# A change to a kernel

A Trainium2 kernel in raw Bass. Each change is traced through the code before it is run; then its result is given, and at the end why.

## The inputs

From the reference program:

~~~python
kernel_name = 'mk_gnn_ffn_d2_gnn_r8_9b8248'
~~~

The reference program's inputs, by name, type and shape:

~~~text
x: float32 [6250, 256]
src: int32 [100000]
dst: int32 [100000]
edge_attr_128: float32 [100000, 128]
L0_gnn_W: float32 [256, 8, 32]
L0_gnn_att_src: float32 [8, 32]
L0_gnn_att_dst: float32 [8, 32]
L0_gnn_bias: float32 [256]
L0_ffn_gamma: float32 [256]
L0_ffn_beta: float32 [256]
L0_ffn_Wr: float32 [256, 8]
L0_ffn_br: float32 [8]
L0_ffn_W1: float32 [8, 256, 512]
L0_ffn_b1: float32 [8, 512]
L0_ffn_W2: float32 [8, 512, 256]
L0_ffn_b2: float32 [8, 256]
L1_gnn_W_edge: float32 [128, 256]
L1_gnn_b_edge: float32 [256]
L1_gnn_W1: float32 [256, 256]
L1_gnn_b1: float32 [256]
L1_gnn_W2: float32 [256, 256]
L1_gnn_b2: float32 [256]
L1_gnn_eps: float32 []
L1_gnn_gamma: float32 [256]
L1_gnn_beta: float32 [256]
L1_ffn_router_w1: float32 [256, 128]
L1_ffn_router_b1: float32 [128]
L1_ffn_router_w2: float32 [128, 6]
L1_ffn_router_b2: float32 [6]
L1_ffn_expert_w1: float32 [6, 256, 256]
L1_ffn_expert_b1: float32 [6, 256]
L1_ffn_expert_w2: float32 [6, 256, 256]
L1_ffn_expert_b2: float32 [6, 256]
L1_ffn_expert_w3: float32 [6, 256, 256]
L1_ffn_expert_b3: float32 [6, 256]
~~~

## The kernel

This version passes the check below. Parts that the changes do not touch are left out, as marked.

~~~python
import concourse.bass as bass
from concourse import mybir
from contextlib import ExitStack
fp32 = mybir.dt.float32
bf16 = mybir.dt.bfloat16
i32 = mybir.dt.int32
i16 = mybir.dt.int16
u32 = mybir.dt.uint32
ALU = mybir.AluOpType
ACT = mybir.ActivationFunctionType
AX = mybir.AxisListType
P = 128
N = 6250
D = 256
KD = D // P
E = 100000
HEADS = 8
HD = D // HEADS
# ... lines 19 to 22 left out
NT = -(-N // P)
FULL_T = N // P
TAIL = N - FULL_T * P
CB = 8
EB = CB * P
NB = -(-E // EB)
NCH = NB * CB
# ... lines 30 to 35 left out
HC = CB // 2
BQ = P // CB
# ... lines 38 to 46 left out
NA = NT + 1
XW = D + 2
REGION = NT * P + GN
HW = HD + 1
MSG = HEADS * HW
SC = 2 * CB
NS = NCH // SC
SLOTS = 4
# ... lines 55 to 59 left out
def new_semaphore(nc, mem, ctx, name):
    s = ctx.enter_context(nc.semaphore(name))
    mem.used.append(s)
    return s
def gather_semaphore(nc, mem, name):
    return mem.top.enter_context(nc.semaphore(name))
# ... lines 66 to 71 left out
    mem.used = []
def body_pairs(eng, mem, body):
    at = slice(body, body + 1) if isinstance(body, int) else bass.ds(body, 1)
# ... lines 75 to 78 left out
    before = eng.snap(further + body)
    return first, count, before, further
def two_pairs(nc, eng, mem, body):
    at = slice(body, body + 2) if isinstance(body, int) else bass.ds(body, 2)
# ... lines 83 to 90 left out
def phase_front(nc, mem, a):
    WN = MSG + HEADS
    XB, HB_ = 2, 2
    with ExitStack() as ctx:
        sb = lambda n, s, d=fp32: ctx.enter_context(nc.sbuf_tensor(f"fr_{n}", s, d))
        pb = lambda n, s: ctx.enter_context(nc.psum_tensor(f"fr_{n}", s, fp32))
        sem = lambda n: new_semaphore(nc, mem, ctx, f"fr_{n}")
        room = mem.acc[:, :, :].rearrange("p t f -> p (t f)")
# ... lines 99 to 123 left out
        Wh = lambda k: W[:, k, 0:MSG].rearrange("p (h w) -> p h w", w=HW)
# ... lines 125 to 148 left out
        block = ctx.enter_context(nc.Block(no_gpsimd_drain=True))
# ... lines 150 to 180 left out
        def _(sp):
# ... lines 182 to 187 left out
            def store(n):
                s = n % HB_
                sp.wait_ge(h_taken, (n + 1) * RT)
                sp.dma_start(mem.h_table[n * RT * P:(n + 1) * RT * P, :].rearrange("(t p) f -> p t f", p=P),
                             hs[:, s, :, 0:MSG]).then_inc(h_stored[s], 16)
            store(0)
            sp.wait_ge(step, 6)
            sp.dma_start(mem.reset_flat[0:1].unsqueeze(0), first_reset[:, :]).then_inc(stored, 16)
# ... lines 196 to 210 left out
            sp.dma_start(flat[:, :, :], mem.range_flat[:, :].unsqueeze(0)).then_inc(back, 16)
# ... lines 212 to 219 left out
            sp.dma_start(mem.flags[:, :, :].rearrange("o k w -> o (k w)"),
                         mem.flags_flat[:, :].rearrange("k w -> (k w)").unsqueeze(0)).then_inc(flags_in, 16)
# ... lines 222 to 225 left out
        def _(dve):
# ... lines 227 to 253 left out
            def take(n):
# ... lines 255 to 257 left out
                v.tensor_copy(mem.a_node[:, tiles, 0:HEADS],
                              hs[:, s, :, 0:MSG].rearrange("p t (h w) -> p t h w", w=HW)[:, :, :, HD])
                v.tensor_copy(mem.a_node[:, tiles, HEADS:2 * HEADS], hs[:, s, :, MSG:WN]).then_inc(a_taken, 1)
# ... lines 261 to 270 left out
            for k in range(KD):
                for w in range(2):
                    v.tensor_tensor(prod[:, k, w, :].rearrange("p (h d) -> p h d", d=HD), Wh(k)[:, :, 0:HD],
                                    att[:, w, :].rearrange("p (h d) -> p h d", d=HD), ALU.mult).then_inc(prods, 1)
            norms(0)
            dve.wait_ge(prods, 2 * KD)
            for k in range(KD):
                for w, of in enumerate((Wh(k)[:, :, HD], W[:, k, MSG:WN])):
                    v.tensor_reduce(of, prod[:, k, w, :].rearrange("p (h d) -> p h d", d=HD), AX.X, ALU.add).then_inc(w_ready, 1)
# ... lines 280 to 315 left out
            for w, op in ((0, ALU.min), (1, ALU.max)):
                ins = v.tensor_reduce(mm[:, w, :], ps_m[0:CQ, w, :].rearrange("q (b c) -> q b c", c=CB), AX.X, op)
# ... lines 318 to 331 left out
            for h in range(2):
                at = slice(h * HEADS // 2, (h + 1) * HEADS // 2)
                v.tensor_copy(chain_rows[:, 0, at, 1:SC], any_end[:, 0, 0:SC - 1].unsqueeze(1)
                              .to_broadcast([NS, HEADS // 2, SC - 1])).then_inc(ends_step, 1)
                v.tensor_copy(chain_rows[:, 1, at, 1:SC], any_end[:, 1, SC - 1:0:-1].unsqueeze(1)
                              .to_broadcast([NS, HEADS // 2, SC - 1])).then_inc(ends_step, 1)
# ... lines 338 to 352 left out
            batches = lambda t: t[:, :].rearrange("p (b c) -> p b c", c=CB)
# ... lines 354 to 359 left out
            v.tensor_tensor(batches(rel_i), batches(mem.dst_e), base_f[:, 0:NB].unsqueeze(2).to_broadcast([P, NB, CB]),
# ... lines 361 to 367 left out
            v.tensor_scalar(mem.in_next[:, :], past_f[:, 0:NB], p_col, None, ALU.is_gt).then_inc(windowed, 1)
            v.tensor_scalar(mem.in_first[:, :], past_f[:, 0:NB], p_col, None, ALU.is_le).then_inc(windowed, 1)
# ... lines 370 to 446 left out
        def _(act):
            for k in range(KD):
                act.dma_start(Wh(k)[:, :, 0:HD], a["L0_gnn_W"][k * P:(k + 1) * P, :, :]).then_inc(w_in, 16)
# ... lines 450 to 452 left out
            for raw, e in ((raw_src, a["src"]), (raw_dst, a["dst"])):
# ... lines 454 to 456 left out
                act.dma_start(raw[edge_rows:edge_rows + 1, CQ - 1, 0:E % P],
                              e[whole + edge_rows * P:E].unsqueeze(0)).then_inc(loaded, 16)
# ... lines 459 to 462 left out
            act.dma_start(raw_next[edge_rows:edge_rows + 1, CQ - 1, 0:E % P - 1],
                          a["dst"][whole + 1 + edge_rows * P:E].unsqueeze(0)).then_inc(loaded, 16)
# ... lines 465 to 505 left out
def tile_at(tensor, t, w=None):
    if isinstance(t, int):
        return tensor[:, t, :] if w is None else tensor[:, t, 0:w]
    ap = tensor[:, bass.ds(t, 1), :] if w is None else tensor[:, bass.ds(t, 1), 0:w]
    return ap.rearrange("p a f -> p (a f)")
def col(tensor, t):
    return tensor[:, t:t + 1] if isinstance(t, int) else tensor[:, bass.ds(t, 1)]
# ... lines 513 to 520 left out
def cols(tensor, at, n):
    return tensor[:, at:at + n] if isinstance(at, int) else tensor[:, bass.ds(at, n)]
def chunks(tensor, at, n):
    return tensor[:, at:at + n, :] if isinstance(at, int) else tensor[:, bass.ds(at, n), :]
def last_plus(n, b):
    return not isinstance(b, int) or b + n < NB
def gather_rows(pool, mem, msg, landed, k, j):
    c, s = k * SC + j, k % SLOTS
    pool.indirect_dma_start(msg[:, s, j, :], None, mem.h_table[:, :],
                            bass.IndirectOffsetOnAxis(ap=mem.src_idx[:, c:c + 1].bitcast(u32), axis=0)).then_inc(landed[s], 16)
def phase_node_scores(nc, mem, msg, landed):
    with ExitStack() as ctx:
        sb = lambda n, s, d=fp32: ctx.enter_context(nc.sbuf_tensor(f"ns_{n}", s, d))
        sem = lambda n: new_semaphore(nc, mem, ctx, f"ns_{n}")
        both = sb("both", [P, NT, 2 * HEADS])
# ... lines 536 to 545 left out
        ps = ctx.enter_context(nc.psum_tensor("ns_ps", [P, 2 * 512], fp32))
        ps_e = ctx.enter_context(nc.psum_tensor("ns_pse", [P, 512], fp32))
        ps_n = ctx.enter_context(nc.psum_tensor("ns_psn", [P, 512], fp32))
# ... lines 549 to 552 left out
        block = ctx.enter_context(nc.Block(no_gpsimd_drain=True))
# ... lines 554 to 561 left out
        def _(pool):
            for j in range(AHEAD):
                gather_rows(pool, mem, msg, landed, 0, j)
        @block.scalar
        def _(act):
            for t in range(0, NA, RT):
                n = min(RT, NA - t)
                nc.scalar.activation(mem.acc[:, t:t + n, :].rearrange("p t f -> p (t f)"),
                                     mem.zeros[:, 0:1].to_broadcast([P, n * MSG]), ACT.Copy).then_inc(cleared, 1)
            act.wait_ge(cleared, NR + 1)
        @block.vector
        def _(dve):
# ... lines 574 to 576 left out
            def body(b):
                for j in range(CB):
                    c = b * CB + j
                    nc.vector.tensor_copy(ends[:, 0, :], cols(mem.src_idx, c, 1).to_broadcast([P, P])).then_inc(ends_ready, 1)
                    nc.vector.tensor_copy(ends[:, 1, :], cols(mem.dst_e, c, 1).to_broadcast([P, P])).then_inc(ends_ready, 1)
# ... lines 582 to 584 left out
                    with dve.Fori(0, NT) as t:
                        q = c * NT + t
                        dve.wait_ge(ends_taken, 2 * c + 2)
                        nc.vector.tensor_scalar(inside[:, :], end_rows[:, 0, :], col(mem.node_id, t), None,
# ... lines 589 to 592 left out
                    nc.vector.tensor_copy(spread[:, :, :], a_src[:, :].unsqueeze(2).to_broadcast([P, HEADS, P]))\
# ... lines 594 to 596 left out
                    with dve.Fori(0, NT) as t:
                        q = c * NT + t
                        dve.wait_ge(taken, c + 1)
                        nc.vector.tensor_scalar(inside[:, :], end_rows[:, 1, :], col(mem.node_id, t), None,
# ... lines 601 to 604 left out
                        nc.vector.tensor_tensor(cand[:, :, :], rows[:, :, :],
                                                outside[:, :].unsqueeze(1).to_broadcast([P, HEADS, P]), ALU.add).then_inc(step, 1)
# ... lines 607 to 609 left out
                        nc.vector.tensor_tensor(tile_at(best_src, t), tile_at(best_src, t), best[:, :], ALU.max).then_inc(step, 1)
# ... lines 611 to 619 left out
            for k in range(PARTS):
                part = mem.parts[:, 0:NT, k * 2 * HEADS:(k + 1) * 2 * HEADS]
                nc.vector.tensor_copy(part, left).then_inc(split, 1)
                dve.wait_ge(split, 2 * k + 4)
                if k < PARTS - 1:
                    nc.vector.tensor_tensor(rest[:, k, :, :], left, part, ALU.subtract).then_inc(split, 1)
# ... lines 626 to 628 left out
        def _(pe):
            def body(b):
                for j in range(CB):
                    c = b * CB + j
# ... lines 633 to 636 left out
                    with pe.Fori(0, NT) as t:
                        pe.wait_ge(inside_ready, c * NT + t + 1)
                        nc.tensor.matmul(ps_n[:, 0:HEADS], inside[:, :], tile_at(mem.a_node, t)[:, 0:HEADS],
# ... lines 640 to 645 left out
def phase_attention(nc, mem, acc, msg, landed):
    LEAD = 3
    with ExitStack() as ctx:
        sb = lambda n, s, d=fp32: ctx.enter_context(nc.sbuf_tensor(f"at_{n}", s, d))
        sem = lambda n: new_semaphore(nc, mem, ctx, f"at_{n}")
        member = [sb(f"member{k}", [P, CB, P]) for k in range(3)]
        first_t = sb("first_t", [P, 2, EB], bf16)
        more_t = sb("more_t", [P, EB], bf16)
        apart = [sb(f"apart{p}", [P, CB, P], bf16) for p in range(2)]
        dst_row = sb("dst_row", [P, 2, EB], i16)
        zeros = sb("zeros", [P, P], bf16)
        first_parts = sb("first_parts", [P, 2, 2, PT], bf16)
        more_parts = sb("more_parts", [P, 2, PT], bf16)
        resets = sb("resets", [P, 2, 2, P])
        chain_reset = sb("chain_reset", [1, 2, 2 * P])
        of_dst = sb("of_dst", [P, 2, SC, 2 * HEADS])
        score, shift, above = sb("score", [P, HEADS, SC]), sb("shift", [P, HEADS, SC]), sb("above", [P, HEADS, SC])
        run_f, run_b, run_to, run_max = (sb(n, [P, P]) for n in ("run_f", "run_b", "run_to", "run_max"))
        carry_row, carry_col = sb("carry_row", [1, 2, HEADS, SC]), sb("carry_col", [P, 2])
        bound = sb("bound", [1, 2, HEADS])
        early, fall, scale, scale_1 = (sb(n, [1, HEADS]) for n in ("early", "fall", "scale", "scale_1"))
        ps_a = ctx.enter_context(nc.psum_tensor("at_ps", [P, 3, 512], fp32))
        ps_s = ctx.enter_context(nc.psum_tensor("at_pss", [P, 2, 512], fp32))
# ... lines 669 to 674 stand in the diff
        first_cut, more_cut = sem("first_cut"), sem("more_cut")
# ... lines 676 to 681 stand in the diff
        more_ready, more_summed, more_out = sem("more_ready"), sem("more_summed"), sem("more_out")
        slot_read = sem("slot_read")
        reset_in = [sem(f"reset_in{s}") for s in range(2)]
        chain_in = [sem(f"chain_in{s}") for s in range(2)]
        dst_in = [sem(f"dst_in{s}") for s in range(2)]
        CHAINED = 6
        turn = ps_t[:, 0:P]
        turn_back = ps_t[:, P:2 * P]
        cross = [ps_c[0:1, w * VW:w * VW + P] for w in range(2)]
        edge_of = [ps_c[0:1, w * VW + P:(w + 1) * VW] for w in range(2)]
# ... lines 692 to 697 stand in the diff
            rounds = (NS - LEAD - 1) // SLOTS
            with eng.Fori(0, rounds) as i:
                for s in range(SLOTS):
                    do(SLOTS * i + s, s, i)
            for k in range(rounds * SLOTS, NS):
                do(k, k % SLOTS, k // SLOTS)
        def later(n, k, s, i):
            return k + n, (s + n) % SLOTS, i + (s + n) // SLOTS
        def has(n, k):
            return not isinstance(k, int) or k + n < NS
# ... lines 708 to 710 left out
        def _(sp):
            for k in range(NS):
# ... lines 713 to 725 left out
                sp.dma_start(chain_reset[:, k % 2, :], mem.chain_flat[k, :].unsqueeze(0)).then_inc(chain_in[k % 2], 16)
        @block.gpsimd
        def _(pool):
            for k in range(NS):
                if k >= SLOTS:
                    pool.wait_ge(slot_read, k - SLOTS + 1)
                for j in range(AHEAD if k == 0 else 0, SC):
                    gather_rows(pool, mem, msg, landed, k, j)
        @block.vector
        def _(dve):
# ... lines 736 to 742 left out
            def mark(dst, b, r):
                return nc.vector.scalar_tensor_tensor(dst[:, :, :], mem.iota_row[:, :].unsqueeze(1).to_broadcast([P, CB, P]),
                                                      col(mem.neg_base, r),
                                                      cols(mem.key_e, b * CB, CB).unsqueeze(2).to_broadcast([P, CB, P]),
                                                      op0=ALU.subtract, op1=ALU.is_equal)
            def mark_t(k, p):
                dve.wait_ge(dst_in[p], 16 * k + 16)
                if not isinstance(k, int) or k > 0:
                    dve.wait_ge(first_spread, 2 * k + (p - 1))
                nc.vector.tensor_scalar(first_t[:, p, :], dst_row[:, p, :], col(mem.node_of, 2 * k + p), None,
                                        ALU.is_equal).then_inc(first_marked, 1)
            def mark_more_t(k, p, pair):
                _, count, further = pair
                with dve.If(count > 1):
                    with dve.Fori(1, count) as r:
                        dve.wait_ge(more_spread, further + r)
                        nc.vector.tensor_scalar(more_t[:, :], dst_row[:, p, :], col(mem.neg_base, r), col(mem.node_of, 2 * k + p),
                                                ALU.add, ALU.is_equal).then_inc(more_marked, 1)
            def take_spread(k, s):
                for p in range(2):
                    ins = nc.vector.tensor_reduce(of_dst[:, s % 2, p * CB:(p + 1) * CB, :],
                                                  ps_s[:, p, 0:CB * PT].rearrange("p (c k h) -> p c h k", c=CB, k=PARTS),
                                                  AX.X, ALU.add)
                ins.then_inc(taken, 1)
            def scores(k, s, i):
                dve.wait_ge(landed[s], 16 * SC * (i + 1))
                dve.wait_ge(taken, k + 1)
                if not isinstance(k, int) or k > 0:
# ... lines 771 to 789 left out
            def flag(k, w):
                return mem.flags[0:1, k, w:w + 1] if isinstance(k, int) else \
# ... lines 792 to 801 left out
                                               op0=ALU.add, op1=ALU.max).then_inc(chained, 1)
            def scan_edges(k, s, i):
                dve.wait_ge(carry_in, k + 1)
                nc.vector.tensor_tensor_scan(run_to[:, :], resets[:, s % 2, 0, :], turn, carry_col[:, 0:1],
                                             ALU.add, ALU.max).then_inc(scanned, 1)
                dve.wait_ge(scanned, 4 * k + 3)
                nc.vector.tensor_tensor_scan(run_max[:, ::-1], resets[:, s % 2, 1, ::-1], run_to[:, ::-1], carry_col[:, 1:2],
# ... lines 809 to 814 stand in the diff
                nc.vector.tensor_tensor(shift[:, :, :], score[:, :, :], above[:, :, :], ALU.subtract).then_inc(shifted, 1)
            def scale_less_one(k):
                dve.wait_ge(scale_in, k + 1)
                nc.vector.tensor_scalar(scale_1[:, :], scale[:, :], 1.0, None, ALU.subtract).then_inc(scale_ready, 1)
            def add_rows(bank, k, p, t):
                b = 2 * k + p
                nc.vector.scalar_tensor_tensor(tile_at(acc, t), ps_a[:, bank, 0:MSG], col(mem.in_first, b), tile_at(acc, t),
                                               op0=ALU.mult, op1=ALU.add)
                after = (t + 1).with_bounds(min_val=0, max_val=NA - 1)
                return nc.vector.scalar_tensor_tensor(tile_at(acc, after), ps_a[:, bank, 0:MSG], col(mem.in_next, b),
                                                      tile_at(acc, after), op0=ALU.mult, op1=ALU.add)
            def add_first(k, p, pairs):
                dve.wait_ge(first_out, 2 * k + p + 2)
                dve.wait_ge(first_summed, 2 * k + p + 3)
                if p == 0:
# ... lines 830 to 839 stand in the diff
                dve.wait_ge(first_out, 2 * k + 2)
                dve.wait_ge(more_out, further + 1)
                of_tile = tile_at(acc, first).rearrange("p (h w) -> p h w", w=HW)
                nc.vector.scalar_tensor_tensor(of_tile, ps_r[:, 0:HEADS].unsqueeze(2).to_broadcast([P, HEADS, HW]), 1.0, of_tile,
                                               op0=ALU.add, op1=ALU.mult).then_inc(rescaled, 1)
            def further_windows(k, p, pairs):
                first, count, further = pairs
                with dve.If(count > 1):
                    with dve.Fori(1, count) as r:
                        dve.wait_ge(first_out, 2 * k + 4)
                        dve.wait_ge(more_out, further + r)
                        mark(member[2], 2 * k + p, r).then_inc(more_ready, 1)
# ... lines 852 to 873 left out
            def body(k, s, i):
                nxt = later(1, k, s, i)
                pairs = two_pairs(nc, dve, mem, 2 * k)
                if has(1, k):
                    scores(*nxt)
                weigh(k, s, 0)
                if has(1, k):
                    scan_chunks(*nxt)
                if has(2, k):
                    take_spread(k + 2, (s + 2) % SLOTS)
                weigh(k, s, 1)
                if has(LEAD, k):
                    ahead = two_pairs(nc, dve, mem, 2 * k + 2 * LEAD)
                    mark_t(k + LEAD, 0)
                if has(1, k):
# ... lines 889 to 892 left out
                if has(1, k):
                    scan_edges(*nxt)
                weigh(k, s, 3)
                if has(LEAD, k):
                    mark_t(k + LEAD, 1)
                if has(1, k):
# ... lines 899 to 904 left out
                if has(LEAD, k):
# ... lines 906 to 909 left out
        def _(pe):
            pe.wait_ge(made, 2)
            def spread_scores(k, pairs, free=None):
# ... lines 913 to 916 left out
                for p in range(2):
                    pe.wait_ge(first_cut, 2 * k + (p + 1))
                    pe.wait_ge(first_marked, 2 * k + (p + 1))
                    for j in range(CB):
# ... lines 921 to 925 left out
                for p in range(2):
                    _, count, further = pairs[p]
                    with pe.If(count > 1):
                        with pe.Fori(1, count) as r:
                            pe.wait_ge(more_cut, further + r)
                            pe.wait_ge(more_marked, further + r)
                            for j in range(CB):
# ... lines 933 to 950 left out
                    ins = nc.tensor.matmul(ps_t[:, 2 * P + w:2 * P + w + 1], carry_row[:, w, :, :].rearrange("p h c -> p (h c)"),
                                           mem.ones[0:1, 0:1], start=True, stop=True)
                ins.then_inc(carried, 1)
            def turn_max(k):
                pe.wait_ge(scanned, 4 * k + 4)
                nc.tensor.transpose(turn_back, run_max[:, :], mem.ident[:, :]).then_inc(turned_back, 1)
            def spread_scale(k):
                pe.wait_ge(scale_ready, k + 1)
                pe.wait_ge(first_ready, 2 * k + 1)
                nc.tensor.matmul(ps_r[:, 0:HEADS], member[0][0:1, 0, :], scale_1[:, :], start=True, stop=True).then_inc(scale_spread, 1)
            def products(which, k, s, p, half):
                for j in range(half * HC, (half + 1) * HC):
                    c = p * CB + j
                    ins = nc.tensor.matmul(ps_a[:, which, 0:MSG], member[which][:, j, :], msg[:, s, c, :], start=(j == 0), stop=(j == CB - 1))
                return ins
            def first_half(k, s, p, half):
# ... lines 967 to 972 stand in the diff
                    ins.then_inc(first_summed, 1)
            def further_windows(k, s, p, pairs):
                _, count, further = pairs
                with pe.If(count > 1):
                    with pe.Fori(1, count) as r:
                        pe.wait_ge(more_ready, further + r)
# ... lines 979 to 987 left out
            def body(k, s, i):
                if has(1, k):
# ... lines 990 to 993 left out
                if has(1, k):
                    cross_chunks(k + 1)
                first_half(k, s, 0, 1)
                if has(1, k):
                    carry_columns(k + 1)
                if has(LEAD, k):
                    ahead = two_pairs(nc, pe, mem, 2 * k + 2 * LEAD)
                first_half(k, s, 1, 0)
                if has(1, k):
# ... lines 1003 to 1006 left out
                if has(LEAD, k):
# ... lines 1008 to 1010 left out
        def _(act):
            def cut(out, tile, k, p):
                b = 2 * k + p
                nc.scalar.activation(out[:, 0, :], tile_at(mem.parts, tile), ACT.Copy, scale=col(mem.in_first, b))
                return nc.scalar.activation(out[:, 1, :], tile_at(mem.parts, (tile + 1).with_bounds(min_val=0, max_val=NA - 1)),
                                            ACT.Copy, scale=col(mem.in_next, b))
            def cut_first(k, pairs):
                for p in range(2):
                    if not isinstance(k, int) or k > 0:
                        act.wait_ge(first_spread, 2 * k + (p - 1))
                    cut(first_parts[:, p, :, :], pairs[p][0], k, p).then_inc(first_cut, 1)
            def key_distance(k, p):
                b = 2 * k + p
                if not isinstance(k, int) or k > 0:
                    act.wait_ge(first_ready, b - 1)
                for j in range(CB):
                    ins = nc.scalar.activation(apart[p][:, j, :], mem.iota_row[:, :], ACT.Abs,
                                               bias=col(mem.key_e, b * CB + j), scale=-1.0)
                ins.then_inc(apart_ready, 1)
            def mark_first(k, p):
# ... lines 1031 to 1033 left out
                nc.scalar.activation(member[p][:, :, :], apart[p][:, :, :], ACT.Relu, bias=mem.ones[:, 0:1], scale=-1.0)\
# ... lines 1035 to 1040 left out
                            act.wait_ge(more_spread, further + r)
                            cut(more_parts, tile_of(first, r), k, p).then_inc(more_cut, 1)
            def take_carry(k):
                act.wait_ge(carried, k + 1)
                nc.scalar.activation(carry_col[:, :], ps_t[:, 2 * P:2 * P + 2], ACT.Copy).then_inc(carry_in, 1)
            def scale_of(k):
                act.wait_ge(chained, CHAINED * k + 5)
# ... lines 1048 to 1053 stand in the diff
                cut_first(k, pairs)
                cut_further(k, pairs)
            for p in range(2):
                key_distance(0, p)
            for p in range(2):
                mark_first(0, p)
            take_carry(0)
            scale_of(0)
            weights(0, 0)
            def body(k, s, i):
                if has(LEAD, k):
                    ahead = two_pairs(nc, act, mem, 2 * k + 2 * LEAD)
                    cut_first(k + LEAD, ahead)
                if has(1, k):
# ... lines 1068 to 1074 left out
                if has(LEAD, k):
# ... lines 1076 to 1079 left out
def phase_route(nc, mem, a, m, src):
    NE, BUFS = m.experts, 3
    with ExitStack() as ctx:
        sb = lambda n, s, d=fp32: ctx.enter_context(nc.sbuf_tensor(f"{m.name}r_{n}", s, d))
        pb = lambda n, s: ctx.enter_context(nc.psum_tensor(f"{m.name}r_{n}", s, fp32))
        sem = lambda n: new_semaphore(nc, mem, ctx, f"{m.name}r_{n}")
# ... lines 1086 to 1091 left out
        part = lambda n: sb(n, [P, RT, NE])
        L, L2, same, cand, at, number, region = (part(n) for n in ("L", "L2", "same", "cand", "at", "number", "region"))
        hot = [part(f"hot{w}") for w in range(2)]
        low, total, pos_f = sb("low", [P, RT]), sb("total", [P, RT]), sb("pos_f", [P, RT])
        top = [sb(f"top{w}", [P, NT]) for w in range(2)]
        diff, ex, sums = sb("diff", [P, NT]), sb("ex", [P, NT]), sb("sums", [P, NT])
        pos = sb("pos", [P, NR, 2, RT], i32)
        before = sb("before", [P, P])
# ... lines 1100 to 1109 left out
        if m.attention is not None:
            heads = m.attention[:, :, :].rearrange("p t (h w) -> p t h w", w=HW)
# ... lines 1112 to 1128 left out
        block = ctx.enter_context(nc.Block(no_gpsimd_drain=True))
# ... lines 1130 to 1142 left out
        def _(sp):
# ... lines 1144 to 1154 left out
            if m.router_hidden:
                sp.dma_start(wr1[:, :, :], a["L1_ffn_router_w1"].rearrange("(k p) h -> p k h", p=P)).then_inc(w_in, 16)
                sp.dma_start(br1[:, :], a["L1_ffn_router_b1"].unsqueeze(1), allow_slow_non_contiguous=True).then_inc(w_in, 16)
# ... lines 1158 to 1213 left out
        def _(dve):
# ... lines 1215 to 1220 left out
            wide = lambda of: of.unsqueeze(2).to_broadcast([P, RT, NE])
# ... lines 1222 to 1228 left out
            def denominators(tiles):
                chain(v.tensor_scalar(den[:, tiles, :], heads[:, tiles, :, HD], 1e-16, None, ALU.add))
                chain(v.reciprocal(den[:, tiles, :], den[:, tiles, :]))
            def scale(n):
                tiles = slice(n * RT, (n + 1) * RT)
                chain(v.tensor_tensor(part_x[:, :, :].rearrange("p t (h d) -> p t h d", d=HD), heads[:, tiles, :, 0:HD],
                                      den[:, tiles, :].unsqueeze(3).to_broadcast([P, RT, HEADS, HD]), ALU.mult))
                dve.sem_inc(heads_read, 1)
                dve.wait_ge(bias_in, 16)
                chain(v.tensor_tensor(part_x[:, :, :], part_x[:, :, :], bias[:, :].unsqueeze(1).to_broadcast([P, RT, D]), ALU.add))
# ... lines 1239 to 1264 left out
            def take_logits(n):
                dve.wait_ge(r_done, (n + 1) * RT)
                chain(v.tensor_tensor(L[:, :, :], ps_l[:, n % 2, 0:RT * NE].rearrange("p (t e) -> p t e", e=NE),
                                      br[:, :].unsqueeze(1).to_broadcast([P, RT, NE]), ALU.add))
# ... lines 1269 to 1364 left out
            chain(v.tensor_scalar(sums[:, :], ex[:, :], 1.0, None, ALU.add))
            chain(v.reciprocal(m.w12[:, :, 0], sums[:, :]))
# ... lines 1367 to 1458 left out
        def _(act):
# ... lines 1460 to 1491 left out
            def soften(n):
                act.wait_ge(raised, n + 1)
                nc.scalar.activation(L[:, :, :], L[:, :, :], ACT.Exp).then_inc(softened, 1)
# ... lines 1495 to 1521 left out
            nc.scalar.activation(ex[:, :], diff[:, :], ACT.Exp).then_inc(exp_done, 1)
# ... lines 1523 to 1526 left out
        ins = nc.scalar.activation(xT[:, k, 0:w], ps_t[:, k, 0:w], ACT.Identity,
                                   bias=m.gb[:, 1, k:k + 1], scale=m.gb[:, 0, k:k + 1])
    return ins
def phase_experts(nc, mem, a, m):
    NE, LAYERS = m.experts, len(m.weights)
    HB, hiddens = m.HB, m.hiddens
    HPG = hiddens * HB
    with ExitStack() as ctx:
        sb = lambda n, s, d=fp32: ctx.enter_context(nc.sbuf_tensor(f"{m.name}e_{n}", s, d))
        pb = lambda n, s: ctx.enter_context(nc.psum_tensor(f"{m.name}e_{n}", s, fp32))
        sem = lambda n: new_semaphore(nc, mem, ctx, f"{m.name}e_{n}")
# ... lines 1538 to 1554 left out
        block = ctx.enter_context(nc.Block(no_gpsimd_drain=True))
# ... lines 1556 to 1642 left out
        def _(act):
# ... lines 1644 to 1649 left out
            def turned(g):
                act.wait_ge(tr_done, g + 1)
                feature_major(nc, m, xT, ps_t, EN).then_inc(xt_ready, 1)
                act.wait_ge(dest_ready, g if isinstance(g, int) and g > 0 else (g if not isinstance(g, int) else 1))
                of = whose[:, g & 1, :, :] if isinstance(g, int) else \
# ... lines 1655 to 1666 left out
def phase_combine(nc, mem, m, out=None):
# ... lines 1668 to 1671 left out
    with ExitStack() as ctx:
        sb = lambda n, s, d=fp32: ctx.enter_context(nc.sbuf_tensor(f"{m.name}c_{n}", s, d))
        sem = lambda n: new_semaphore(nc, mem, ctx, f"{m.name}c_{n}")
# ... lines 1675 to 1677 left out
        block = ctx.enter_context(nc.Block(no_gpsimd_drain=True))
        @block.vector
        def _(dve):
            for n, (t0, nt) in enumerate(BLOCKS):
                s = n % BUFS
                dve.wait_ge(rows_in[s], 16 * (n // BUFS + 1))
                for w in range(2):
                    for j in range(nt):
                        t = t0 + j
                        ins = nc.vector.scalar_tensor_tensor(tile_at(mem.X, t), rows[:, s, j, w, :], m.w12[:, t, w:w + 1],
                                                             tile_at(mem.X, t), op0=ALU.mult, op1=ALU.add)
# ... lines 1689 to 1715 left out
def phase_combine_norm(nc, mem, m, xn, bias_ap, table):
# ... lines 1717 to 1720 left out
    with ExitStack() as ctx:
        sb = lambda n, s: ctx.enter_context(nc.sbuf_tensor(f"cn_{n}", s, fp32))
        sem = lambda n: new_semaphore(nc, mem, ctx, f"cn_{n}")
# ... lines 1724 to 1731 left out
        block = ctx.enter_context(nc.Block(no_gpsimd_drain=True))
# ... lines 1733 to 1758 left out
        def _(dve):
# ... lines 1760 to 1792 left out
            def add_bias(n):
                dve.wait_ge(scaled, n + 1)
                v.tensor_tensor(xn[:, tiles_of(n), 0:D], xn[:, tiles_of(n), 0:D],
                                bias[:, :].unsqueeze(1).to_broadcast([P, BLOCKS[n][1], D]), ALU.add).then_inc(biased, 1)
# ... lines 1797 to 1829 left out
def sparse_moe(nc, mem, a, m, src, out=None):
    with ExitStack() as ctx:
        sb = lambda n, s, d=fp32: ctx.enter_context(nc.sbuf_tensor(f"{m.name}_{n}", s, d))
# ... lines 1833 to 1849 left out
        if out is None:
            phase_combine_norm(nc, mem, m, mem.acc, a["L1_gnn_b_edge"], mem.xn_table)
        else:
            phase_combine(nc, mem, m, out)
def phase_edge_messages(nc, mem, a, acc):
    RING = 4
    with ExitStack() as ctx:
        sb = lambda n, s, d=fp32: ctx.enter_context(nc.sbuf_tensor(f"em_{n}", s, d))
        pb = lambda n, s: ctx.enter_context(nc.psum_tensor(f"em_{n}", s, fp32))
        sem = lambda n: new_semaphore(nc, mem, ctx, f"em_{n}")
        We = sb("We", [P, D])
        msg = sb("msg", [P, RING, CB, D])
        attr = sb("attr", [P, 2, CB, ED])
        attr_t = sb("attr_t", [P, 2, EB])
        member = [sb(f"member{k}", [P, CB, P]) for k in range(3)]
        ps_t = pb("pst", [P, 2, HC * P])
        ps_e = [pb(f"pse{s}", [P, HC, D]) for s in range(2)]
        ps_a = pb("psa", [P, 2, 512])
# ... lines 1868 to 1874 left out
        block = ctx.enter_context(nc.Block(no_gpsimd_drain=True))
# ... lines 1876 to 1885 left out
        def _(sp):
            sp.dma_start(We[:, :], a["L1_gnn_W_edge"]).then_inc(w_in, 16)
            def load(b, s, i):
                sp.wait_ge(tr_done, 2 * b + 2)
                if isinstance(b, int) and b == NB - 1:
# ... lines 1891 to 1896 left out
                else:
                    rows = a["edge_attr_128"][b * EB:(b + 1) * EB, :] if isinstance(b, int) else \
# ... lines 1899 to 1902 left out
        def _(pool):
            for b in range(NB):
# ... lines 1905 to 1907 left out
                for j in range(CB):
                    c = b * CB + j
                    pool.indirect_dma_start(msg[:, s, j, :], None, mem.xn_table[:, :],
# ... lines 1911 to 1913 left out
        def _(dve):
            dve.sem_inc(acc_done, 1)
            nc.vector.memset(acc[:, :, 0:D], 0.0).then_inc(cleared, 1)
            dve.wait_ge(cleared, 1)
            def mark(dst, b, r):
                return nc.vector.scalar_tensor_tensor(dst[:, :, :], mem.iota_row[:, :].unsqueeze(1).to_broadcast([P, CB, P]),
                                                      col(mem.neg_base, r),
                                                      cols(mem.key_e, b * CB, CB).unsqueeze(2).to_broadcast([P, CB, P]),
                                                      op0=ALU.subtract, op1=ALU.is_equal)
            def mark_first(b, s):
                mark(member[s % 2], b, 0).then_inc(first_ready, 1)
            def add(b, s, i):
                dve.wait_ge(landed[s], 16 * CB * (i + 1))
                for h in range(2):
                    half = slice(h * HC, (h + 1) * HC)
                    dve.wait_ge(e_done, 2 * b + (h + 5))
                    nc.vector.tensor_tensor(msg[:, s, half, :], ps_e[h][:, :, :], msg[:, s, half, :], ALU.add)\
                        .then_inc(add_done, 1)
            def accumulate(q, b, t, bank):
                dve.wait_ge(acc_done, q + 1)
                dve.wait_ge(summed, q + 2)
                sums = ps_a[:, bass.ds(bank, 1), 0:D].rearrange("p a f -> p (a f)")
                after = (t + 1).with_bounds(min_val=0, max_val=NA - 1)
                nc.vector.scalar_tensor_tensor(tile_at(acc, t, D), sums, col(mem.in_first, b), tile_at(acc, t, D),
                                               op0=ALU.mult, op1=ALU.add)
                nc.vector.scalar_tensor_tensor(tile_at(acc, after, D), sums, col(mem.in_next, b), tile_at(acc, after, D),
# ... lines 1940 to 1942 left out
            def body(b, s, i):
                first, count, before, further = body_pairs(dve, mem, b)
                with dve.If(count > 1):
                    with dve.Fori(1, count) as r:
                        dve.wait_ge(summed, before + r + is_further(r))
                        mark(member[2], b, r).then_inc(more_ready, 1)
# ... lines 1949 to 1955 left out
        def _(pe):
# ... lines 1957 to 1960 left out
            def turn(b, s, i, free=None):
                pe.wait_ge(attr_in[s % 2], 16 * (i + 1))
                for h in range(2):
                    pe.wait_ge(at_ready, 2 * b + (h + 1))
                    for j in range(HC):
                        ins = nc.tensor.transpose(ps_t[:, h, j * P:(j + 1) * P], attr[:, s % 2, h * HC + j, :], mem.ident[:, :])
# ... lines 1967 to 1969 left out
            def edge_linear(b, s):
                for h in range(2):
                    pe.wait_ge(at_ready, 2 * b + (h + 3))
                    pe.wait_ge(add_done, 2 * b + (h - 1))
                    for j in range(HC):
                        c = h * HC + j
                        ins = nc.tensor.matmul(ps_e[h][:, j, :], attr_t[:, s % 2, c * P:(c + 1) * P], We[:, :], start=True, stop=True)
                    ins.then_inc(e_done, 1)
            def products(bank, marks, s, b):
                for j in range(CB):
                    if bank == 0 and j % HC == 0:
                        pe.wait_ge(relu_done, 2 * b + (j // HC + 1))
                    ins = nc.tensor.matmul(ps_a[:, bank, 0:D], marks[:, j, :], msg[:, s, j, :], start=(j == 0), stop=(j == CB - 1))
# ... lines 1983 to 1985 left out
            for h in range(2):
                pe.wait_ge(at_ready, h + 3)
                for j in range(HC):
                    c = h * HC + j
                    ins = nc.tensor.matmul(ps_e[h][:, j, :], attr_t[:, 0, c * P:(c + 1) * P], We[:, :], start=True, stop=True)
                ins.then_inc(e_done, 1)
            def body(b, s, i):
# ... lines 1993 to 1999 left out
                products(0, member[s % 2], s, b).then_inc(summed, 1)
                with pe.If(count > 1):
                    with pe.Fori(1, count) as r:
                        pe.wait_ge(more_ready, further + r)
                        pe.wait_ge(acc_done, before + r + is_further(r))
                        products(1, member[2], s, b).then_inc(summed, 1)
            batches(pe, body)
        @block.scalar
        def _(act):
            act.sem_inc(at_ready, 2)
            def take_attr(b, s):
                for h in range(2):
                    act.wait_ge(tr_done, 2 * b + (h + 5))
                    act.wait_ge(e_done, 2 * b + (h + 1))
                    nc.scalar.activation(attr_t[:, s % 2, h * HC * P:(h + 1) * HC * P], ps_t[:, h, :], ACT.Copy)\
# ... lines 2015 to 2017 left out
            def body(b, s, i):
                for h in range(2):
                    half = slice(h * HC, (h + 1) * HC)
                    act.wait_ge(add_done, 2 * b + (h + 1))
                    nc.scalar.activation(msg[:, s, half, :], msg[:, s, half, :], ACT.Relu).then_inc(relu_done, 1)
# ... lines 2023 to 2025 left out
def hidden_of(acc, g, k, j=0, nt=None):
    w = min(GN, (NT - g * GT) * P)
    at = g * GT * MSG + k * w
    return acc[:, :, :].rearrange("p t f -> p (t f)")[:, at + j * P:at + (w if nt is None else (j + nt) * P)]
def phase_node_hidden(nc, mem, a, acc, scale, shift):
    NQ = NG + 1
    with ExitStack() as ctx:
        sb = lambda n, s, d=fp32: ctx.enter_context(nc.sbuf_tensor(f"ml_{n}", s, d))
        pb = lambda n, s: ctx.enter_context(nc.psum_tensor(f"ml_{n}", s, fp32))
        sem = lambda n: new_semaphore(nc, mem, ctx, f"ml_{n}")
# ... lines 2036 to 2051 left out
        block = ctx.enter_context(nc.Block(no_gpsimd_drain=True))
# ... lines 2053 to 2062 left out
        def _(dve):
# ... lines 2064 to 2067 left out
            def rows(g):
                if g >= 2:
                    dve.wait_ge(tr_done, g - 1)
                for j in range(tiles(g)):
                    t = g * GT + j
                    v.tensor_scalar(xn[:, t % 2, :], tile_at(mem.X, t), col(mem.mean, t), col(mem.rstd, t),
                                    ALU.subtract, ALU.mult).then_inc(xn_done, 1)
                    dve.wait_ge(xn_done, t + 1)
                    v.scalar_tensor_tensor(hs[:, g % 2, j, :], xn[:, t % 2, :], eps1[:, 0:1], tile_at(acc, t, D),
                                           op0=ALU.mult, op1=ALU.add).then_inc(hs_ready, 1)
            def see(g):
                dve.wait_ge(h2_ready, g + 1)
                w = min(GN, N - g * GN)
                for k in range(KD):
                    v.bn_stats(stats[:, k, g, :], hidden_of(acc, g, k)[:, 0:w]).then_inc(seen, 1)
# ... lines 2083 to 2094 left out
            v.tensor_scalar(shift[:, :], mv[:, :, 1], EPS, None, ALU.add).then_inc(step, 1)
# ... lines 2096 to 2100 left out
            v.tensor_tensor(shift[:, :], mv[:, :, 0], scale[:, :], ALU.mult).then_inc(step, 1)
            dve.wait_ge(step, 7)
            v.tensor_tensor(shift[:, :], vecs[:, 3, :], shift[:, :], ALU.subtract).then_inc(step, 1)
# ... lines 2104 to 2143 left out
        def _(act):
# ... lines 2145 to 2155 left out
            def second(g):
                act.wait_ge(m2_done, g + 1)
                w = tiles(g) * P
                for k in range(KD):
                    ins = nc.scalar.activation(hidden_of(acc, g, k), ps_h[:, 1, k, 0:w], ACT.Identity, bias=vecs[:, 1, k:k + 1])
# ... lines 2161 to 2171 left out
            nc.scalar.activation(std[:, :], shift[:, :], ACT.Sqrt).then_inc(rooted, 1)
def build(nc, a, out):
    mem = Mem()
    mem.NBP = CQ * BQ
    top = ExitStack()
    with top:
        sb = lambda n, s, d=fp32: top.enter_context(nc.sbuf_tensor(n, s, d))
        mem.x_sorted = nc.dram_tensor("x_sorted", [8 * REGION, XW], fp32, kind="Internal").ap()
        mem.y_table = nc.dram_tensor("y_table", [2 * NT * P + 2 * GN, D], fp32, kind="Internal").ap()
        mem.tick = top.enter_context(nc.semaphore("tick"))
        mem.used, mem.top = [], top
        dr = lambda n, s, d=fp32: nc.dram_tensor(n, s, d, kind="Internal").ap()
        mem.dst_flat, mem.reset_flat = dr("dst_flat", [NCH * P], i16), dr("reset_flat", [NCH * P + 1])
        mem.chain_flat, mem.flags_flat = dr("chain_flat", [NS, 2 * P]), dr("flags_flat", [NS, 3])
        mem.range_flat = dr("range_flat", [2, mem.NBP], i32)
        mem.h_table, mem.xn_table = dr("h_table", [NT * P, MSG]), dr("xn_table", [NT * P, D])
        mem.ident = sb("ident", [P, P])
        mem.perm = sb("perm", [P, 2, VW])
        mem.flags = sb("flags", [1, NS, 3])
        mem.iota_row = sb("iota_row", [P, P])
        mem.node_id = sb("node_id", [P, NT])
        mem.neg_base = sb("neg_base", [P, NT])
        mem.ones = sb("ones", [P, P])
        mem.zeros = sb("zeros", [P, P])
        mem.src_idx = sb("src_idx", [P, NCH], i32)
        mem.dst_e, mem.key_e = sb("dst_e", [P, NCH]), sb("key_e", [P, NCH])
        mem.node_of, mem.in_first, mem.in_next = sb("node_of", [P, NB]), sb("in_first", [P, NB]), sb("in_next", [P, NB])
        mem.general_steps = sb("general_steps", [1, 1], i32)
        mem.ranges = sb("ranges", [1, mem.NBP], i32)
        mem.mean, mem.rstd = sb("mean", [P, NT]), sb("rstd", [P, NT])
        mem.room = sb("room", [P, SLOTS * SC * MSG])
        mem.X = mem.room[:, 0:NT * D].rearrange("p (t f) -> p t f", f=D)
        mem.spare = mem.room[:, NT * D:]
        acc = mem.acc = sb("acc", [P, NA, MSG])
        with ExitStack() as inner:
            mem.parts = inner.enter_context(nc.sbuf_tensor("parts", [P, NA, PT], bf16))
# ... lines 2208 to 2210 left out
            msg = mem.room[:, :].rearrange("p (s c f) -> p s c f", s=SLOTS, c=SC)
# ... lines 2212 to 2260 left out
~~~

## The check

Each version is built for the chip and then run in the instruction-level simulator with its race detector on. The run must end, and the outputs must be finite and agree with the reference within bounds. A version can fail by a data race, a semaphore race, a deadlock, NaN or inf, wrong values, a read of memory that it has not written, or a refusal by the build. The simulator fills memory that was never written with NaN and refuses most reads of bytes that still belong to an earlier tile.

## Change 1, to the kernel above

~~~diff
--- before.py
+++ after.py
@@ -669,6 +669,7 @@
         ps_t = ctx.enter_context(nc.psum_tensor("at_pst", [P, 512], fp32))
         ps_c = ctx.enter_context(nc.psum_tensor("at_psc", [P, 512], fp32))
         ps_r = ctx.enter_context(nc.psum_tensor("at_psr", [P, 512], fp32))
+        WEIGHTS, IOTA = HEADS, HEADS + 2 * P
         made, taken = sem("made"), sem("taken")
         first_marked, first_spread = sem("first_marked"), sem("first_spread")
         more_marked, more_spread = sem("more_marked"), sem("more_spread")
@@ -676,6 +677,7 @@
         scored, turned, scanned, crossed = sem("scored"), sem("turned"), sem("scanned"), sem("crossed")
         chained, carried, carry_in, turned_back = sem("chained"), sem("carried"), sem("carry_in"), sem("turned_back")
         shifted, weighted, msg_done = sem("shifted"), sem("weighted"), sem("msg_done")
+        weight_out = sem("weight_out")
         scale_in, scale_ready, scale_spread, rescaled = sem("scale_in"), sem("scale_ready"), sem("scale_spread"), sem("rescaled")
         apart_ready = sem("apart_ready")
         first_ready, first_summed, first_out = sem("first_ready"), sem("first_summed"), sem("first_out")
@@ -692,6 +694,8 @@
         block = ctx.enter_context(nc.Block(no_gpsimd_drain=True))
         def heads_first(tile, h0):
             return tile[:, :, h0:h0 + HEADS].rearrange("p c h -> p h c")
+        def weight_row(s):
+            return ps_r[:, WEIGHTS + s % 2 * P:WEIGHTS + (s % 2 + 1) * P]
         def weight_col(s):
             return msg[:, s, :, :].rearrange("p c (h w) -> p h c w", w=HW)[:, :, :, HD]
         def steps(eng, do):
@@ -809,6 +813,8 @@
                                              ALU.add, ALU.max).then_inc(scanned, 1)
             def shift_scores(k, s, i):
                 dve.wait_ge(turned_back, k + 1)
+                if not isinstance(k, int) or k > 0:
+                    dve.wait_ge(weighted, k)
                 nc.vector.tensor_tensor(above[:, :, :], turn_back.rearrange("p (h c) -> p h c", c=SC),
                                         heads_first(of_dst[:, s % 2, :, :], HEADS), ALU.max).then_inc(shifted, 1)
                 dve.wait_ge(shifted, 2 * k + 1)
@@ -830,10 +836,11 @@
                     dve.wait_ge(rescaled, k + 1)
                 add_rows(p, k, p, pairs[0]).then_inc(first_out, 1)
             def weigh(k, s, quarter):
-                dve.wait_ge(weighted, k + 1)
+                dve.wait_ge(weight_out, k + 1)
                 part = msg[:, s, quarter * HC:(quarter + 1) * HC, :].rearrange("p c (h w) -> p (c h) w", w=HW)
+                of_part = weight_row(s)[:, quarter * HC * HEADS:(quarter + 1) * HC * HEADS]
                 nc.vector.tensor_tensor(part[:, :, 0:HD], part[:, :, 0:HD],
-                                        part[:, :, HD:HW].to_broadcast([P, HC * HEADS, HD]), ALU.mult).then_inc(msg_done, 1)
+                                        of_part.unsqueeze(2).to_broadcast([P, HC * HEADS, HD]), ALU.mult).then_inc(msg_done, 1)
             def rescale(k, pairs):
                 first, _, further = pairs
                 dve.wait_ge(scale_spread, k + 1)
@@ -967,6 +974,8 @@
                 if half == 0:
                     pe.wait_ge(first_ready, 2 * k + p + 1)
                     pe.wait_ge(first_out, 2 * k + p + 1)
+                    if p == 0:
+                        pe.wait_ge(weighted, k + 1)
                 pe.wait_ge(msg_done, 4 * k + 2 * p + half + 1)
                 ins = products(p, k, s, p, half)
                 if half == 1:
@@ -1048,6 +1057,9 @@
                 nc.scalar.activation(scale[:, :], fall[:, :], ACT.Exp).then_inc(scale_in, 1)
             def weights(k, s):
                 act.wait_ge(shifted, 2 * k + 2)
+                if not isinstance(k, int) or k > 1:
+                    act.wait_ge(msg_done, 4 * k - 4)
+                nc.scalar.activation(weight_row(s).rearrange("p (c h) -> p h c", h=HEADS), shift[:, :, :], ACT.Exp).then_inc(weight_out, 1)
                 nc.scalar.activation(weight_col(s), shift[:, :, :], ACT.Exp).then_inc(weighted, 1)
             for k in range(LEAD):
                 pairs = two_pairs(nc, act, mem, 2 * k)
~~~

### Trace

1. Hunks in order.
   - (a) Constants `WEIGHTS, IOTA = HEADS, HEADS + 2 * P` = 8 and 264; no memory.
   - (b) New semaphore `weight_out`.
   - (c) `weight_row(s)`: `ps_r` columns 8..135 or 136..263, by the parity of s.
   - (d) `shift_scores`: Vector waits `weighted >= k` before it rewrites `shift`.
   - (e) `weigh`: waits `weight_out` in place of `weighted`; in1 moves from column HD of `msg` to `ps_r`.
   - (f) `first_half`: PE waits `weighted >= k + 1` at p = 0, half = 0.
   - (g) `weights`: a `msg_done >= 4 * k - 4` wait and a second Exp, written into `ps_r`.

2. Shapes for (c), (e) and (g). D = 256, HEADS = 8, HD = 32, HW = 33, CB = 8, HC = 4, SC = 16. `shift` is [P, 8, 16], and `weight_row(s)` has 128 columns split as (c h) with h = 8, so c = 16 and the view is [P, 8, 16]. It fits. A quarter takes 4 * 8 = 32 columns; quarters 0..3 cover 0..127. `part` is [P, 32, 33], its data part [P, 32, 32], and `of_part` broadcasts to [P, 32, 32]. The last column used is 263 of 512.

3. Operand legality. ScalarE writes fp32 to PSUM, which is allowed. VectorE takes one PSUM input (`of_part`) beside one SBUF input, and the Trainium skill's PSUM page permits one. PSUM totals 3 + 2 + 1 + 1 + 1 = 8 banks, and the diff adds no tensor. Legal.

4. Who writes the weights before the first read? `weights(0, 0)` runs ahead of the ACT body and gives `weight_out` = 1; `weigh(0, 0, 0)` waits for 1. At k = 1 the wait is 2, and the half is columns 136..263, written by `weights(1, 1)`. The modulo agrees through the loop because SLOTS = 4 is even; the last step k = NS - 1 uses s = k % 4, with the same parity as k. No unwritten read.

5. Does reuse of a half overtake its reader? `weights(2, 2)` rewrites columns 8..135 after `msg_done >= 4`. Each step makes four increments, so 4 means all of `weigh(0, ...)` is done. At k = 3 it is 8, covering steps 0 and 1. In the symbolic loop, k = 1 gives 0, which holds at once. The bytes are safe.

6. Is `shift` rewritten while the second Exp reads it? `weigh` used to wait for `weighted`, which covered this; now it waits only for the first Exp. `shift_scores(k)` waits `weighted >= k`, so steps 0..k-1 have finished both Exps. At k = 1 the wait is 1. Closed by the added line.

7. Does PE read column HD of `msg` before its Exp? The old chain was `weighted`, then `weigh`, then `msg_done`. `first_half(k, s, 0, 0)` now waits `weighted >= k + 1` itself, and later halves follow on the PE queue. The Exp into `weight_col` writes column HD, while `weigh` touches only 0:HD, so the two may overlap in time on disjoint bytes. Closed.

8. Deadlock? ACT at step k + 1 needs `shifted` 2k + 4 and `msg_done` 4k; the latter comes from `weigh(k-1)`, earlier on Vector. Vector's `weighted >= k + 1` at `shift_scores(k+1)` comes from `weights(k)`, which `weigh(k)` already needed up to its first Exp. PE's wait is for ACT's `weights(k)`. The printed new waits all point backwards.

9. The bank. `at_psr` is [P, 512] fp32, one 2 KiB bank. Its earlier users were PE, `nc.tensor.matmul(ps_r[:, 0:HEADS], ... scale_1 ...)` in `spread_scale`, and Vector, `ps_r[:, 0:HEADS].unsqueeze(2)` in `rescale`. Now ACT writes it and Vector reads it four times a step. The Trainium skill's PSUM page says that two different engines on one bank and quadrant at once collide even at disjoint columns, so separate columns are no defence. All three use all 128 partitions.

10. ACT write against Vector's `weigh`: can `weights(k+1)` overlap `weigh(k)` in the other half? `msg_done >= 4k` does not exclude it. The `shifted` 2k + 4 wait comes from `shift_scores(k+1)`, which needs `turned_back` from `turn_max(k+1)`, itself after `scan_edges(k+1)`. In Vector's body `scan_edges(*nxt)` stands before `weigh(k, s, 3)`; the call of `shift_scores` is in a left-out line, apparently under the following `if has(1, k)`. If there, Vector's FIFO puts all four quarters before it. This pair plausibly closes.

11. PE write against Vector's `weigh` and ACT's Exp. `spread_scale(k)` waits only `scale_ready >= k + 1` and `first_ready >= 2 * k + 1`. The first comes from Vector's `scale_less_one(k)` behind `scale_of(k)`, whose input `chained` 6k + 5 belongs to the chunk chain before the scan of edges; the second comes from ACT's marking. Neither says that `weights(k)` has finished or that `weigh(k)` is over. At k = 0, ACT issues `scale_of(0)` and then `weights(0, 0)`: Vector turns `scale` into `scale_1`, PE may write `ps_r[:, 0:8]`, and ACT writes `ps_r[:, 8:136]` once `shifted` is 2. Nothing printed in either function orders the pair.

12. Could PE's queue position close it? The call is in a left-out line. After `first_half(k, s, 0, 0)`, PE has `weighted` k + 1 and `msg_done` 4k + 1, but `weigh(k, s, 1)` can still read the bank. Before that half, even ACT's write can meet it. Only a place before `turn_max(k)`, or after the last half and before the next `turn_max`, would fence both neighbours.

13. Vector's `rescale(k)` against `weights(k+1)`: `rescale` waits `scale_spread`, `first_out` 2k + 2 and `more_out`, and ACT's new Exp waits neither `rescaled` nor `scale_spread`. If `rescale(k)` follows `shift_scores(k+1)` on Vector, ACT writes the bank while Vector reads columns 0:8. The diff's waits guard `shift`, the halves and column HD, and none names the old tenants of the bank.

14. Weighing. Bytes, shapes, counts and progress close. The exposed fault is bank sharing in `ps_r`: `spread_scale` by PE and `rescale` by Vector beside the new ACT writes and `weigh` reads, with no printed wait between them. Left-out call positions could fence it by accident, but they must do so for several pairs at once. The forecast is a PSUM bank conflict reported as a data race.

Verdict before the run: it fails with a data race (chance of passing: 27 in 100).

### Result

The version failed with a data race.

~~~text
PsumBankConflict: PSUM bank conflict (core 0): PE WRITE(at_psr) and the earlier DVE READ(at_psr) both use PSUM bank 7, partitions 0-31, and nothing orders them: the earlier instruction is DVE instruction #242 and engine PE is only synchronized with DVE instructions through #241.
Prior Instruction I-5773 : DVE TensorTensor wait:S[at_weight_out]>=R[DVE_tmp_5762] out=[dt.float32@room_set:[[16896, 128], [33, 32], [1, 32]]] in=[dt.float32@room_set:[[16896, 128], [33, 32], [1, 32]], dt.float32@at_psr_set+8:[[512, 128], [1, 32], [0, 32]]] op=AluOpType.mult  update:S[at_msg_done]++1
Current Instruction I-8579 :  PE Matmult wait:S[at_first_ready]>=R[PE_tmp_8576] out=[dt.float32@at_psr_set:[[512, 128], [1, 8]]] in=[dt.float32@at_scale_1_set:[[8, 1], [1, 8]], dt.float32@at_member0_set:[[1024, 1], [1, 128]]] start_tensor_calc=True stop_tensor_calc=True tile_size=(32, 128) tile_position=(0, 0)  update:S[at_scale_spread]++1
~~~

## Trying a fix

Step 11 found it. The reader, DVE #242, is quarter 0 of `weigh`; PE's `scale_1` product is synchronized only through #241. Bank 7 cannot hold both. A repair must move `spread_scale` and step 13's `rescale` to a PE/Vector bank whose reuse is ordered: `ps_a` bank 0.

~~~diff
--- before.py
+++ after.py
@@ -848,5 +848,6 @@
                 dve.wait_ge(more_out, further + 1)
                 of_tile = tile_at(acc, first).rearrange("p (h w) -> p h w", w=HW)
-                nc.vector.scalar_tensor_tensor(of_tile, ps_r[:, 0:HEADS].unsqueeze(2).to_broadcast([P, HEADS, HW]), 1.0, of_tile,
+                dve.wait_ge(first_summed, 2 * k + 3)
+                nc.vector.scalar_tensor_tensor(of_tile, ps_a[:, 0, MSG:MSG + HEADS].unsqueeze(2).to_broadcast([P, HEADS, HW]), 1.0, of_tile,
                                                op0=ALU.add, op1=ALU.mult).then_inc(rescaled, 1)
             def further_windows(k, p, pairs):
@@ -965,5 +966,6 @@
                 pe.wait_ge(scale_ready, k + 1)
                 pe.wait_ge(first_ready, 2 * k + 1)
-                nc.tensor.matmul(ps_r[:, 0:HEADS], member[0][0:1, 0, :], scale_1[:, :], start=True, stop=True).then_inc(scale_spread, 1)
+                pe.wait_ge(first_out, 2 * k + 1)
+                nc.tensor.matmul(ps_a[:, 0, MSG:MSG + HEADS], member[0][0:1, 0, :], scale_1[:, :], start=True, stop=True).then_inc(scale_spread, 1)
             def products(which, k, s, p, half):
                 for j in range(half * HC, (half + 1) * HC):
~~~

Columns 264 to 271 of `ps_a` bank 0 are free. `first_out` at 2k + 1 puts PE after the previous read of that bank, and `first_summed` at 2k + 3 puts `rescale` after the products. The left-out call of `spread_scale` likely precedes `first_half(k, s, 0, 0)`; between the halves its start flag would break the sum. `rescale` comes after `weigh(k, s, 1)`, so a deadlock is unlikely. `ps_r` keeps only ACT and Vector, ordered by `weight_out` and `shifted`. Chance of passing: 84 in 100.

The patched version passed the check.

The run confirms that moving the scale ends the PE conflict on `ps_r`; it does not prove either added wait alone, and the patched version was not run on a chip. "Bank 7 cannot hold both" and "must move" are too strong: ordered accesses may share a bank. The calls of `spread_scale`, `rescale` and `shift_scores` stand on left-out lines, so the place of PE's product, the absence of a deadlock and the order of ACT's Exp after `weigh` on `ps_r` were inferred from the printed parts. The patch cures the fault, but `rescale` can no longer overlap the p = 0 products.

## Why change 1 failed

The Trainium skill's PSUM page decides it: a TensorE write and a VectorE read at once on one bank and quadrant raise an error even at disjoint columns, and the reader mostly gets wrong data. On a chip the weights that `weigh` reads can be wrong. Before the change, `weigh` took its weights from column HD of `msg` in SBUF, so it never met `spread_scale` in PSUM.

The trace in hindsight. Step 11 decided it, on the bank rule of step 9.

Step 12 has one false claim: "Only a place before `turn_max(k)`", or one after the last half, "would fence both neighbours". A place before `turn_max(k)` would deadlock: `spread_scale(k)` waits for `scale_ready` from Vector's `scale_less_one(k)`, issued after `shift_scores(k)`, which waits for `turned_back` from `turn_max(k)`.

Steps 10, 12 and 13 rested on left-out call positions. The result settles the doubt about `spread_scale` and `weigh`. The pairs of ACT's Exp with `spread_scale` and with `rescale`, in steps 11 and 13, were not reported; the patched version removes them, since PE's scale and its reader leave `ps_r`. Step 10's pair stays there, and that version passes.

To carry over. When a change moves data into unused columns of a PSUM tensor, list every access that another engine makes to that bank in the same 32-partition quadrants, and find the wait or chain of waits that orders it with each new access, since disjoint columns do not separate two engines.
